# Moving the gate-bias constant setup (index and language-id casts, bias scaling) from the Vector queue to the GpSimd queue

A Trainium2 kernel in raw Bass, reviewed for correctness before it was run.

## The reference

~~~python
import numpy as np
import jax
import jax.numpy as jnp
def _softmax(x, axis=-1):
    return jax.nn.softmax(x, axis=axis)
def _gelu(x):
    return jax.nn.gelu(x, approximate=True)
def _silu(x):
    return jax.nn.silu(x)
def _sigmoid(x):
    return jax.nn.sigmoid(x)
def _layernorm(x, axis=-1, eps=1e-05):
    m = jnp.mean(x, axis=axis, keepdims=True)
    v = jnp.var(x, axis=axis, keepdims=True)
    return (x - m) / jnp.sqrt(v + eps)
def _scatter_add(tgt, idx, src, axis=0):
    return tgt.at[idx].add(src)
def _segment_sum(src, seg, n):
    return jax.ops.segment_sum(src, seg, n)
kernel_name = 'mk_cond_resid_d2_seqx_r4_52c477'
def setup_inputs(seed: int=0):
    np.random.seed(seed)
    _w = jnp.asarray
    def _rec_inputs():
        import jax
        import jax.numpy as jnp
        _rk = jax.random.key(seed)
        x = -0.000125 + 0.9999 * jax.random.normal(jax.random.fold_in(_rk, 1), (8, 256, 1024), jnp.float32)
        _lenS = 256 - jax.random.randint(jax.random.fold_in(_rk, 7), (8,), 0, max(1, 256 // 4) + 1, jnp.int32)
        _lenS2 = 256 - jax.random.randint(jax.random.fold_in(_rk, 8), (8,), 0, max(1, 256 // 4) + 1, jnp.int32)
        itok_B_0_7 = jax.random.randint(jax.random.fold_in(_rk, 11), (8,), 0, 8, jnp.int32)
        itok_B_0_15 = jax.random.randint(jax.random.fold_in(_rk, 12), (8,), 0, 16, jnp.int32)
        return (x, itok_B_0_7, itok_B_0_15)
    x, itok_B_0_7, itok_B_0_15 = _rec_inputs()
    def _L0_cond_setup():
        import jax, jax.numpy as jnp
        import numpy as np
        TOP_K = 2
        LANG_BIAS = 5.0
        SCALING = 32.0 / 16.0
        LANGUAGE_PAD_ID = -1
        key = jax.random.key(seed)
        ks = jax.random.split(key, 6)
        B, T, D, O, E, R = (4, 512, 1024, 1024, 8, 16)
        x = jax.random.normal(ks[0], (B, T, D), dtype=jnp.float32)
        language_ids = jax.random.randint(ks[1], (B,), 0, E).astype(jnp.int64)
        W = jax.random.normal(ks[2], (O, D), dtype=jnp.float32) * (1.0 / np.sqrt(D))
        Wr = jax.random.normal(ks[3], (E, D), dtype=jnp.float32) * (1.0 / np.sqrt(D))
        A = jax.random.normal(ks[4], (E, R, D), dtype=jnp.float32) * (1.0 / np.sqrt(D))
        Bm = jax.random.normal(ks[5], (O, R), dtype=jnp.float32) * 0.0
        Bm = jnp.broadcast_to(Bm, (E, O, R)) + jax.random.normal(ks[5], (E, O, R), dtype=jnp.float32) * 0.02
        return {'x': x, 'language_ids': language_ids, 'W': W, 'Wr': Wr, 'A': A, 'B': Bm}
    _L0_cond_all = _L0_cond_setup()
    _L0_cond_in = {k: v for k, v in _L0_cond_all.items() if k in ('W', 'Wr', 'A', 'B')}
    del _L0_cond_all
    def _L1_cond_setup():
        import jax, jax.numpy as jnp
        import numpy as np
        MAX_LORAS = 16
        IN, OUT = (1024, 1024)
        B, S = (8, 512)
        key = jax.random.key(seed)
        k1, k2, k3 = jax.random.split(key, 3)
        x = jax.random.normal(k1, (B, S, IN), dtype=jnp.float32)
        adapter_ids = jax.random.randint(k2, (B,), 0, MAX_LORAS)
        weight = jax.random.normal(k3, (MAX_LORAS, OUT, IN), dtype=jnp.float32) * 0.02
        return {'x': x, 'adapter_ids': adapter_ids, 'weight': weight}
    _L1_cond_all = _L1_cond_setup()
    _L1_cond_in = {k: v for k, v in _L1_cond_all.items() if k in ('weight',)}
    del _L1_cond_all
    return {'x': x, 'itok_B_0_7': itok_B_0_7, 'itok_B_0_15': itok_B_0_15, 'L0_cond_W': _L0_cond_in['W'], 'L0_cond_Wr': _L0_cond_in['Wr'], 'L0_cond_A': _L0_cond_in['A'], 'L0_cond_B': _L0_cond_in['B'], 'L1_cond_weight': _L1_cond_in['weight']}
def reference(x, itok_B_0_7, itok_B_0_15, L0_cond_W, L0_cond_Wr, L0_cond_A, L0_cond_B, L1_cond_weight):
    import jax
    import jax.numpy as jnp
    def _L0_cond_ref(x, language_ids, W, Wr, A, B):
        import jax, jax.numpy as jnp
        import numpy as np
        TOP_K = 2
        LANG_BIAS = 5.0
        SCALING = 32.0 / 16.0
        LANGUAGE_PAD_ID = -1
        base = jnp.einsum('btd,od->bto', x, W)
        E = Wr.shape[0]
        logits = jnp.einsum('btd,ed->bte', x.astype(jnp.float32), Wr.astype(jnp.float32))
        expert_targets = language_ids
        valid = expert_targets >= 0
        tgt = jnp.where(valid, expert_targets, 0)
        bias = jax.nn.one_hot(tgt, E, dtype=logits.dtype) * LANG_BIAS
        bias = jnp.where(valid[:, None], bias, 0.0)
        logits = logits + bias[:, None, :]
        topw, topi = jax.lax.top_k(logits, TOP_K)
        weights = jax.nn.softmax(topw, axis=-1)
        gates = jnp.sum(jax.nn.one_hot(topi, E, dtype=weights.dtype) * weights[..., None], axis=-2)
        gates = gates.astype(x.dtype)
        h = jnp.einsum('btd,erd->bter', x, A)
        lora_out = jnp.einsum('bter,bte,eor->bto', h, gates, B)
        return base + SCALING * lora_out
    def _L1_cond_ref(x, adapter_ids, weight):
        import jax, jax.numpy as jnp
        import numpy as np
        MAX_LORAS = 16
        IN, OUT = (1024, 1024)
        B, S = (8, 512)
        w = weight[adapter_ids]
        return jnp.einsum('bsi,boi->bso', x, w)
    x = x + _L0_cond_ref(x, itok_B_0_7, L0_cond_W, L0_cond_Wr, L0_cond_A, L0_cond_B)
    x = x + _L1_cond_ref(x, itok_B_0_15, L1_cond_weight)
    return x
_drawn_inputs = setup_inputs
def setup_inputs(seed=0):
    import zlib
    import numpy as np
    out = dict(_drawn_inputs(seed))
    spreads = {}
    factors = {'L0_cond_Wr': 4.977}
    for name, (base, spread) in spreads.items():
        noise = np.random.default_rng([zlib.crc32(name.encode()), seed]).standard_normal(out[name].shape)
        drawn = base * np.exp(spread * noise) if base else spread * noise
        out[name] = jnp.asarray(drawn.astype(out[name].dtype))
    for name, factor in factors.items():
        out[name] = (out[name] * factor).astype(out[name].dtype)
    return out
~~~

## The kernel before

This version passed the check below.

Parts that the change does not touch are left out, as marked.

~~~python
import concourse.bass as bass
from concourse import mybir
from contextlib import ExitStack
def cond_resid_kernel(nc, x, lang_ids, adapter_ids, w0, wr, a, b, w1, out):
    F32 = mybir.dt.float32
    F32R = mybir.dt.float32r
    I32 = mybir.dt.int32
    U32 = mybir.dt.uint32
    ALU = mybir.AluOpType
    ACT = mybir.ActivationFunctionType
    NB, T, D = x.shape
    E, R, _ = a.shape
    NA = w1.shape[0]
    P = 128
    Q = 4
    S = P // Q
    DQ = D // Q
    M = D // P
    HM = M // 2
    HALF = 512
    XT = HALF // P
    TT = T // P
    SPANS = NB * T // (2 * HALF)
    ER = E * R
    FC = ER + E
    LANG_BIAS = 5.0
    SCALING = 2.0
    GATE_STEPS = 10
    WARM = 32
    FILL = 8
    assert ER == P and M == 8 and T == 2 * P and SPANS == 2 and HALF == HM * P
    ORDER = (1, 2, 6, 7, 5, 4, 3)
    AT = {i: j for j, i in enumerate(ORDER)}
    QUARTERS = ("11", "22", "21", "12")
    ADDED = ("11", "22", "12")
# ... lines 36 to 42 left out
    GROUPS = 3
    NW1 = NB * M
    L1_OUTS = NB * 2 * TT
    OUTS = 4
    KEPT = 4
    RAW = 3
    RAW1 = 5
    EARLY = 9
    EARLY_TURNS = 8
    LOADS = ([x_item(0, 0, 0), x_item(0, 0, 1), ("a",), x_item(0, 0, 2), x_item(0, 0, 3)] +
             [("w", m) for m in range(HM)] + [x_item(0, 1, t) for t in range(XT)] + [("w", m) for m in range(HM, M)] + [("b",)] +
             [x_item(1, h, t) for h in range(2) for t in range(XT)])
    N_LOADS = len(LOADS)
    FRONT = 7
    SLOT = {item: k if k < FRONT else (k - FRONT) % RAW for k, item in enumerate(LOADS)}
    for n in range(NW1):
        SLOT["w1", n] = (N_LOADS - FRONT + n) % RAW if n < EARLY else (n - EARLY + RAW) % RAW1
    ALL_LOADS = LOADS + [("w1", n) for n in range(NW1)]
    TURN_AT = {item: k for k, item in enumerate(ALL_LOADS)}
    FILLS, BEFORE = {}, {}
    for s in range(FRONT):
        here = [item for item in ALL_LOADS if SLOT[item] == s]
        for k, item in enumerate(here):
            FILLS[item] = k + 1
            BEFORE[item] = here[k - 1] if k else None
    PIECES = [("xt", t) for t in range(XT)] + [("wt", r) for r in range(HM)]
    PIECES += [("x", 0, 6, t) for t in range(XT)] + [("u", 6, r) for r in range(HM)]
# ... lines 70 to 75 left out
    PIECE_AT = {p: k for k, p in enumerate(PIECES)}
    RING = 8
    UNITS = []
# ... lines 79 to 84 left out
    UNIT_AT = {u: n for n, u in enumerate(UNITS)}
# ... lines 86 to 90 left out
    x1_kept = nc.dram_tensor("x1_kept", [NB, P, M, T], F32, kind="Internal").ap()
    ctx = ExitStack()
    with ctx:
        def sb(name, shape, dt=F32):
            return ctx.enter_context(nc.sbuf_tensor(name, shape, dt))
        def sem(name):
            return ctx.enter_context(nc.semaphore(name))
        OP = HM * HALF
        W_SHAPE, X_SHAPE, RING_SHAPE = [P, 10 * OP], [P, M, D], [P, RING, HALF]
        with nc.sbuf_tensor("weights_f32", W_SHAPE, F32) as weights_f, \
                nc.sbuf_tensor("turned_w_f32", X_SHAPE, F32) as turned_wf, \
                nc.sbuf_tensor("tokens_f32", X_SHAPE, F32) as tokens_f, \
                nc.sbuf_tensor("ring_f32", RING_SHAPE, F32) as ring_f:
# ... lines 104 to 114 left out
        ident = sb("ident", [P, P])
        iota_i = sb("iota_i", [P, E], I32)
        iota_f = sb("iota_f", [P, E])
        lang_i = sb("lang_i", [P, NB], I32)
        lang_f = sb("lang_f", [P, NB])
        bias = sb("bias", [P, NB, E])
        adapters = sb("adapters", [1, NB], I32)
        GT = 2 * XT
# ... lines 123 to 131 left out
        banks = ctx.enter_context(nc.psum_tensor("banks", [P, 8, HALF], F32))
        PLACES = ("1h", "1l", "2h", "2l", "6l", "4h", "7h", "5h", "6h", "3h")
# ... lines 134 to 189 left out
            if i in (1, 2):
                return quarter_x(0, (HM if i == 2 else 0) + k), unit(s, i, k, 0), unit(s, i, k, 1)
            src = unit(s, i, k, 1, ring_f) if i == 6 else own_place(i, k, tokens_f)
            return src, x_part(s, i, k, 0), x_part(s, i, k, 1)
        def main_bank(s, r):
            return banks[:, (4 * s + r) % 8, :]
        def side_bank(s, r):
            return banks[:, (4 * s + 4 + r) % 8, :]
        def feature_bank(s, h, t):
            return (0 if s else 4) + 2 * h + t // 2
        def features_of(s, h):
            at = feature_bank(s, h, 0)
            return banks[:, at:at + 2, 0:2 * FC]
        def gT_ps(s):
            at = 0 if s else 4
            return banks[:, at:at + 2, :]
        def kept_slot(e):
            return stage[:].rearrange("p a (b f) -> p (a b) f", b=2)[:, e % KEPT]
        wr_raw = sums2[:, 0, 0:2 * P]
        spare = stage[:].rearrange("p s f -> p (s f)")
        h_all = spare[:, 0:GT * FC].rearrange("p (j f) -> p j f", j=GT)
        def scratch(k):
            at = GT * FC + k * GT * E
            return spare[:, at:at + GT * E].rearrange("p (j e) -> p j e", j=GT)
        logits, top, hot1, hot2, gates = (scratch(k) for k in range(5))
        raw_loaded = [sem(f"raw_loaded{s}") for s in range(FRONT)]
        wr_loaded = sem("wr_loaded")
        lang_loaded = sem("lang_loaded")
        adapters_loaded = sem("adapters_loaded")
        wr_zeroed = sem("wr_zeroed")
        consts = sem("consts")
        ones_added = sem("ones_added")
        transposed = sem("transposed")
        fac_done = sem("fac_done")
        setup = sem("setup")
        t1_done = sem("t1_done")
        t2_done = sem("t2_done")
        t3_done = sem("t3_done")
        t4_done = sem("t4_done")
        s1_done = sem("s1_done")
        s2_done = sem("s2_done")
        s3_done = sem("s3_done")
        s4_done = sem("s4_done")
        bd_summed = sem("bd_summed")
        hi_done = sem("hi_done")
        lo_done = sem("lo_done")
        steps = sem("steps")
        featured = sem("featured")
        h_copied = sem("h_copied")
        gate_steps = sem("gate_steps")
        drop_ready = sem("drop_ready")
        second_ready = sem("second_ready")
        gated_ready = sem("gated_ready")
        gT_turned = sem("gT_turned")
        gT_hi_done = sem("gT_hi_done")
        gT_done = sem("gT_done")
        lora_done = sem("lora_done")
        p1_copied = sem("p1_copied")
        p1_added = sem("p1_added")
        u2_copied = sem("u2_copied")
        u3_copied = sem("u3_copied")
        summed_up = sem("summed_up")
        c21_copied = sem("c21_copied")
        kept = [sem(f"kept{s}") for s in range(KEPT)]
        x1_hi_done = sem("x1_hi_done")
        x1_ready = sem("x1_ready")
        x1_loaded = [sem(f"x1_loaded{s}") for s in range(2)]
        w1_hi_done = sem("w1_hi_done")
        w1_ready = sem("w1_ready")
        l1_ready = sem("l1_ready")
        l1_copied = sem("l1_copied")
        stored = [sem(f"stored{s}") for s in range(OUTS)]
        def quarter_at(s, quarter, r):
            return 16 * s + HM * QUARTERS.index(quarter) + r
        def added_at(s, quarter, r):
            return 12 * s + HM * ADDED.index(quarter) + r
        def featured_at(s, h, t):
            return GT * s + XT * h + t
        def w1_part(g, low):
            if g % GROUPS == 2:
                return turned_w[:, HM * low:HM * (low + 1)].rearrange("p s (m f) -> p (s m) f", m=2)
            at = 4 * OP * (g % GROUPS) + 2 * OP * low
            return weights[:, at:at + 2 * OP].rearrange("p (m f) -> p m f", m=M)
        def w1_dest(n, low):
            return w1_part(n // HM, low)[:, :, (n % HM) * P:(n % HM + 1) * P]
        W1_TURNS = 4
        TURN_SLOT = [n % 2 if n < EARLY_TURNS else (n - EARLY_TURNS + 2) % W1_TURNS for n in range(NW1)]
        TURN_BEFORE = [max((k for k in range(n) if TURN_SLOT[k] == TURN_SLOT[n]), default=None) for n in range(NW1)]
        def w1_turn(n):
            at = 8 * OP + TURN_SLOT[n] * D
            return weights_f[:, at:at + D]
        def x1_place(row, low, of=tokens):
            at = (row % 2) * XT + (0 if low else 2)
            return of[:, at:at + 2]
        def x1_landed(row):
            if row == 0:
                return x1_place(row, 1, tokens_f)
            if row == 1:
                return turned_wf[:, HM:HM + 2]
            return stage[:] if row % 2 == 0 else sums2[:].rearrange("p (s a) f -> p s (a f)", s=2)
        def x1_part(row, low):
            return x1_place(row, low).rearrange("p s (m f) -> p (s m) f", m=HM)
        def raw_tile(slot):
            return raw[:, slot] if slot < RAW else ring_f[:, 2 * (slot - RAW):2 * (slot - RAW) + 2]\
                .rearrange("p s f -> p (s f)")
        def l1_bank(o):
            return banks[:, (o + 4) % 8, :]
        def fill(engine, item, rows, parts=range(Q)):
            s = SLOT[item]
            for c in parts:
                engine.dma_start(raw_tile(s)[c * S:(c + 1) * S, :].rearrange("p (q j) -> p q j", q=Q),
                                 rows[:, :, c * DQ:(c + 1) * DQ]).then_inc(raw_loaded[s], 16)
        def rows_of(item):
            if item[0] == "a":
                return a_rows[:, :].rearrange("(q s) d -> s q d", s=S)
            if item[0] == "x":
                t0 = item[1] * 2 * HALF + item[2] * HALF + item[3] * P
                return x_rows[t0:t0 + P, :].rearrange("(q s) d -> s q d", s=S)
            return w0.rearrange("(q m s) d -> m s q d", m=M, s=S)[item[1]]
        block = ctx.enter_context(nc.Block())
        @block.sync
        def _(sp):
            def load(item):
                if BEFORE[item]:
                    sp.wait_ge(transposed, TURN_AT[BEFORE[item]] + 1)
                if item[0] == "b":
                    for c in range(Q):
                        sp.dma_start(raw_tile(SLOT[item])[c * S:(c + 1) * S, :].rearrange("p (e f) -> p e f", e=E // Q),
                                     b_pairs[c]).then_inc(raw_loaded[SLOT[item]], 16)
                else:
                    fill(sp, item, rows_of(item))
            def load_w1(n):
                item = ("w1", n)
                if BEFORE[item] in LOADS[:FRONT]:
                    sp.wait_ge(steps, product_end(1, 3))
                else:
                    sp.wait_ge(transposed, TURN_AT[BEFORE[item]] + 1)
                fill(sp, item, w1_rows[bass.ds(ids[n // M] * D, D), :].rearrange("(q m s) d -> m s q d", m=M, s=S)[n % M])
            for item in LOADS[:2]:
                fill(sp, item, rows_of(item), (0, 1))
            for item in LOADS[2:]:
                load(item)
            sp.wait_ge(adapters_loaded, 16)
            ids = [sp.value_load(adapters[0:1, r:r + 1], min_val=0, max_val=NA - 1) for r in range(NB)]
            for n in range(NW1):
                load_w1(n)
        @block.gpsimd
        def _(pool):
            nc.gpsimd.memset(wr_raw, 0.0).then_inc(wr_zeroed, 1)
            nc.gpsimd.memset(ident[:], 0.0).then_inc(consts, 1)
            nc.gpsimd.iota(iota_i[:], [[1, E]], base=0, channel_multiplier=0).then_inc(consts, 1)
            pool.wait_ge(consts, 1)
            nc.gpsimd.affine_select(out=ident[:], in_=ident[:], compare_op=ALU.not_equal, fill=1.0, base=0,
                                    pattern=[[-1, P]], channel_multiplier=1).then_inc(consts, 1)
            pool.wait_ge(consts, 3)
            def add_ones(item):
                m = item[1] % M
                spot = raw_tile(SLOT[item]).rearrange("p (q j) -> p q j", q=Q)[:, :, m * S:(m + 1) * S]
                pool.wait_ge(raw_loaded[SLOT[item]], FILLS[item] * (Q * 16))
                nc.gpsimd.tensor_tensor(spot, spot, ident[:].rearrange("p (q j) -> p q j", q=Q), ALU.add)\
                    .then_inc(ones_added, 1)
            def make_t1(t):
                pool.wait_ge(transposed, TURN_AT[x_item(0, 1, t)] + 1)
                pool.wait_ge(featured, featured_at(0, 0, t) + 1)
                if t == 0:
                    pool.wait_ge(lo_done, PIECE_AT["wt", HM - 1] + 1)
                else:
                    pool.wait_ge(t2_done, t)
                nc.gpsimd.tensor_tensor(half_x(0, t, 0), half_x(1, t, 0), half_x(0, t, 0), ALU.subtract)\
                    .then_inc(t1_done, 1)
            def make_s3(r):
                pool.wait_ge(transposed, TURN_AT["w", HM + r] + 1)
                pool.wait_ge(lo_done, PIECE_AT["wt", r] + 1)
                if r == 0:
                    pool.wait_ge(t2_done, XT)
                else:
                    pool.wait_ge(s2_done, r)
                a11, a21 = quarter_w(7, r), quarter_w(5, r)
                nc.gpsimd.tensor_tensor(a11, a11, a21, ALU.subtract).then_inc(s3_done, 1)
            for m in range(HM):
                add_ones(("w", m))
            make_t1(0)
            make_t1(1)
            make_t1(2)
            add_ones(("w", HM))
            make_t1(3)
            for r in range(1, HM):
                add_ones(("w", HM + r))
                make_s3(r - 1)
            def make_s1(r):
                pool.wait_ge(gate_steps, GATE_STEPS)
                a21, a22 = quarter_w(5, r), quarter_w(4, r)
                nc.gpsimd.tensor_tensor(a21, a21, a22, ALU.add).then_inc(s1_done, 1)
            for r in range(HM):
                make_s1(r)
            for n in range(NW1):
                add_ones(("w1", n))
        @block.vector
        def _(dve):
            def turn(item):
                src = raw_tile(SLOT[item])
                if item[0] == "w":
                    dve.wait_ge(ones_added, item[1] + 1)
                    dst = turned_wf[:, item[1]]
                else:
                    dve.wait_ge(raw_loaded[SLOT[item]], FILLS[item] * (Q * 16))
                if item[0] == "b":
                    dve.wait_ge(steps, product_end(0, 2))
                    nc.vector.transpose(b_turned.rearrange("p (m q k) -> p k q m", m=M, q=Q),
                                        src.rearrange("p (e k r) -> p k e r", e=E // Q, r=R)).then_inc(transposed, 1)
                    return
                if item[0] == "a":
                    nc.vector.transpose(fac[:, :, 0:ER].rearrange("p m (q s) -> p q m s", q=Q),
                                        src.rearrange("p (q m j) -> p q m j", q=Q, m=M)).then_inc(transposed, 1)
                    return
                if item[0] == "x":
                    if item[1] == 1:
                        dve.wait_ge(steps, product_end(0, 3 if item[2] else 4))
                    dst = tokens_f[:, item[2] * XT + item[3]]
                nc.vector.transpose(dst.rearrange("p (m q s) -> p q m s", m=M, q=Q),
                                    src.rearrange("p (q m j) -> p q m j", q=Q, m=M)).then_inc(transposed, 1)
            def low(p):
                dve.wait_ge(hi_done, PIECE_AT[p] + 1)
                if p[0] == "u" and p[1] == 4:
                    dve.wait_ge(s1_done, p[2] + 1)
                if p[0] == "u" and p[1] == 7:
                    dve.wait_ge(s2_done, p[2] + 1)
                if p[0] == "x" and p[2] == 3:
                    dve.wait_ge(t3_done, (p[1] + 1) * XT)
                _, high_part, low_part = sides(p)
                nc.vector.tensor_tensor(low_part, sides(p)[0], high_part.bitcast(F32), ALU.subtract).then_inc(lo_done, 1)
            def lows(kind, *which):
                for r in range(HM):
                    low((kind, *which, r))
            def make_t1(s, t):
                dve.wait_ge(transposed, TURN_AT[x_item(s, 1, t)] + 1)
                dve.wait_ge(featured, featured_at(s, 0, t) + 1)
                dve.wait_ge(lo_done, PIECE_AT[("x", 1, 1, HM - 1) if s else ("xt", t)] + 1)
                nc.vector.tensor_tensor(half_x(0, t, 0), half_x(1, t, 0), half_x(0, t, 0), ALU.subtract)\
                    .then_inc(t1_done, 1)
            def make_t2(s, k):
                if s == 0:
                    dve.wait_ge(t1_done, k + 1)
                    dst, b22, t1 = t2_early[:, :, k * P:(k + 1) * P], half_x(1, k, 1), half_x(0, k, 0)
                    b22, t1 = (v.rearrange("p (m f) -> p m f", m=HM) for v in (b22, t1))
                else:
                    dve.wait_ge(t1_done, 2 * XT)
                    dve.wait_ge(steps, k_end(*UNITS[UNIT_AT[1, 6, k, 1] - RING][0:3]))
                    dst, b22, t1 = unit(1, 6, k, 1, ring_f), quarter_x(1, HM + k), quarter_x(0, k)
                nc.vector.tensor_tensor(dst, b22, t1, ALU.subtract).then_inc(t2_done, 1)
            def make_t3(s, t):
                dve.wait_ge(featured, featured_at(s, 1, t) + 1)
                dve.wait_ge(t1_done, s * XT + t + 1)
                nc.vector.tensor_tensor(half_x(1, t, 0), half_x(1, t, 1), half_x(1, t, 0), ALU.subtract)\
                    .then_inc(t3_done, 1)
            def make_t4(s, k):
                dve.wait_ge(t2_done, s * HM + k + 1)
                if s == 0:
                    b21 = half_x(0, k, 1).rearrange("p (m f) -> p m f", m=HM)
                    t2 = t2_early[:, :, k * P:(k + 1) * P]
                else:
                    b21, t2 = quarter_x(0, HM + k), unit(1, 6, k, 1, ring_f)
                nc.vector.tensor_tensor(b21, b21, t2, ALU.subtract).then_inc(t4_done, 1)
            def sum_bd():
                nc.vector.tensor_tensor(bd_sum, b_turned[:, 0:HALF], b_turned[:, HALF:D], ALU.subtract)\
                    .then_inc(bd_summed, 1)
            def make_s4(r):
                dve.wait_ge(s2_done, r + 1)
                a12 = quarter_w(3, r)
                nc.vector.tensor_tensor(a12, a12, s2_sum(r), ALU.subtract).then_inc(s4_done, 1)
            def make_s3(r):
                dve.wait_ge(transposed, TURN_AT["w", HM + r] + 1)
                dve.wait_ge(lo_done, PIECE_AT["wt", r] + 1)
                a11, a21 = quarter_w(7, r), quarter_w(5, r)
                nc.vector.tensor_tensor(a11, a11, a21, ALU.subtract).then_inc(s3_done, 1)
            def make_s2(r):
                dve.wait_ge(s3_done, r + 1)
                nc.vector.tensor_tensor(s2_sum(r), quarter_w(4, r), quarter_w(7, r), ALU.subtract).then_inc(s2_done, 1)
            def make_gates(s):
                at = lambda step: s * GATE_STEPS + step
                dve.wait_ge(h_copied, 2 * s + 2)
                nc.vector.tensor_tensor(
                    logits.rearrange("p (r t) e -> p r t e", t=TT),
                    h_all[:, :, ER:FC].rearrange("p (r t) e -> p r t e", t=TT),
                    bias[:, s * HM:(s + 1) * HM, :].unsqueeze(2).to_broadcast([P, HM, TT, E]),
                    ALU.add).then_inc(gate_steps, 1)
                dve.wait_ge(gate_steps, at(1))
                nc.vector.tensor_reduce(largest[:], logits, mybir.AxisListType.X, ALU.max)
                for j in range(GT):
                    last_max = nc.vector.max(top[:, j, :], logits[:, j, :])
                last_max.then_inc(gate_steps, 1)
                dve.wait_ge(gate_steps, at(2))
                nc.vector.tensor_tensor(drop[:], top[:, :, 1], largest[:], ALU.subtract).then_inc(drop_ready, 1)
                for j in range(GT):
                    last_index = nc.vector.max_index(top_i[:, j, :], top[:, j, :], logits[:, j, :])
                last_index.then_inc(gate_steps, 1)
                dve.wait_ge(gate_steps, at(3))
                nc.vector.tensor_copy(pick[:], top_i[:, :, 0:2]).then_inc(gate_steps, 1)
                dve.wait_ge(second_ready, s + 1)
                nc.vector.tensor_scalar(total[:], second[:], 1.0, None, ALU.add).then_inc(gate_steps, 1)
                dve.wait_ge(gate_steps, at(5))
                for hot, place in ((hot1, 0), (hot2, 1)):
                    nc.vector.tensor_tensor(hot, iota_f[:].unsqueeze(1).to_broadcast([P, GT, E]),
                                            pick[:, :, place:place + 1].to_broadcast([P, GT, E]), ALU.is_equal)
                nc.vector.reciprocal(share[:], total[:]).then_inc(gate_steps, 1)
                dve.wait_ge(gate_steps, at(6))
                nc.vector.tensor_scalar(gate1[:], share[:], SCALING, None, ALU.mult)
                nc.vector.scalar_tensor_tensor(out=gate2[:], in0=second[:], scalar=SCALING, in1=share[:],
                                               op0=ALU.mult, op1=ALU.mult).then_inc(gate_steps, 1)
                dve.wait_ge(gate_steps, at(7))
                for hot, gate in ((hot1, gate1), (hot2, gate2)):
                    last_hot = nc.vector.tensor_tensor(hot, hot, gate[:].unsqueeze(2).to_broadcast([P, GT, E]),
                                                       ALU.mult)
                last_hot.then_inc(gate_steps, 1)
                dve.wait_ge(gate_steps, at(8))
                nc.vector.tensor_tensor(gates, hot1, hot2, ALU.add).then_inc(gate_steps, 1)
                dve.wait_ge(gate_steps, at(9))
                h = h_all[:, :, 0:ER].rearrange("p j (e r) -> p j e r", e=E)
                nc.vector.tensor_tensor(h, h, gates.unsqueeze(3).to_broadcast([P, GT, E, R]), ALU.mult)\
                    .then_inc(gate_steps, 1)
            def gT_low(s):
                dve.wait_ge(gT_hi_done, s + 1)
                nc.vector.tensor_tensor(gT_lo[:], gT_ps(s), gT_hi[:].bitcast(F32), ALU.subtract).then_inc(gT_done, 1)
            def add_p1(s, r):
                dve.wait_ge(steps, product_end(s, 2, r))
                dve.wait_ge(p1_copied, HM * s + r + 1)
                nc.vector.tensor_tensor(sums13[:, r], side_bank(s, r), sums13[:, r], ALU.add).then_inc(p1_added, 1)
            def add_up(s, quarter, r):
                dve.wait_ge(lora_done, quarter_at(s, quarter, r) + 1)
                if quarter == "11":
                    dve.wait_ge(p1_added, HM * s + r + 1)
                elif quarter == "22":
                    dve.wait_ge(u3_copied, HM * s + r + 1)
                else:
                    dve.wait_ge(u2_copied, HM * s + r + 1)
                e = quarter_at(s, quarter, r)
                if e >= KEPT:
                    dve.wait_ge(kept[e % KEPT], e // KEPT * 16)
                part = (sums2 if quarter == "12" else sums13)[:, r]
                nc.vector.tensor_tensor(kept_slot(e), side_bank(s, r), part, ALU.add).then_inc(summed_up, 1)
            def x1_low(row):
                for j in range(2):
                    dve.wait_ge(x1_hi_done, 2 * row + j + 1)
                    nc.vector.tensor_tensor(x1_place(row, 1)[:, j], x1_landed(row)[:, j],
                                            x1_place(row, 0)[:, j].bitcast(F32), ALU.subtract).then_inc(x1_ready, 1)
            def turn_w1(n):
                item = ("w1", n)
                dve.wait_ge(ones_added, M + n + 1)
                if TURN_BEFORE[n] is not None:
                    dve.wait_ge(w1_ready, TURN_BEFORE[n] + 1)
                else:
                    dve.wait_ge(steps, product_end(1, 6 if TURN_SLOT[n] < 2 else 3))
                nc.vector.transpose(w1_turn(n).rearrange("p (m q s) -> p q m s", m=M, q=Q),
                                    raw_tile(SLOT[item]).rearrange("p (q m j) -> p q m j", q=Q, m=M))\
                    .then_inc(transposed, 1)
            def low_w1(n):
                dve.wait_ge(w1_hi_done, n + 1)
                nc.vector.tensor_tensor(w1_dest(n, 1), w1_turn(n).rearrange("p (m f) -> p m f", m=M),
                                        w1_dest(n, 0).bitcast(F32), ALU.subtract).then_inc(w1_ready, 1)
            turn(x_item(0, 0, 0))
            turn(x_item(0, 0, 1))
            low(("xt", 0))
            turn(("a",))
            dve.wait_ge(wr_loaded, Q * 16)
            nc.vector.transpose(fac[:, :, ER:ER + S], wr_raw.rearrange("p (m j) -> p m j", m=M)).then_inc(fac_done, 1)
            low(("xt", 1))
            turn(x_item(0, 0, 2))
            turn(x_item(0, 0, 3))
            low(("xt", 2))
            dve.wait_ge(consts, 3)
            nc.vector.tensor_copy(iota_f[:], iota_i[:]).then_inc(setup, 1)
            dve.wait_ge(lang_loaded, 16)
            nc.vector.tensor_copy(lang_f[:], lang_i[:]).then_inc(setup, 1)
            turn(("w", 0))
            low(("xt", 3))
            dve.wait_ge(setup, 2)
            nc.vector.tensor_tensor(bias[:], iota_f[:].unsqueeze(1).to_broadcast([P, NB, E]),
                                    lang_f[:].unsqueeze(2).to_broadcast([P, NB, E]), ALU.is_equal).then_inc(setup, 1)
            turn(("w", 1))
            low(("wt", 0))
            dve.wait_ge(setup, 3)
            nc.vector.tensor_scalar(bias[:], bias[:], LANG_BIAS, None, ALU.mult).then_inc(setup, 1)
            turn(("w", 2))
            low(("wt", 1))
            turn(("w", 3))
            low(("wt", 2))
            turn(x_item(0, 1, 0))
            low(("wt", 3))
            turn(x_item(0, 1, 1))
            make_t2(0, 0)
            turn(x_item(0, 1, 2))
            low(("x", 0, 6, 0))
            make_t2(0, 1)
            turn(x_item(0, 1, 3))
            low(("x", 0, 6, 1))
            make_t2(0, 2)
            turn(("w", 4))
            low(("x", 0, 6, 2))
            make_t2(0, 3)
            turn(("w", 5))
            low(("x", 0, 6, 3))
            make_s2(0)
            turn(("w", 6))
            low(("u", 6, 0))
            make_s2(1)
            turn(("w", 7))
            low(("u", 6, 1))
            make_s2(2)
            dve.wait_ge(s3_done, HM - 1)
            make_s3(3)
            make_s2(3)
            low(("u", 6, 2))
            for t in range(XT):
                make_t3(0, t)
                if t == 0:
                    low(("u", 6, 3))
            lows("u", 7)
            for r in range(HM):
                make_s4(r)
            lows("x", 0, 7)
            dve.wait_ge(setup, 4)
            make_gates(0)
            add_p1(0, 0)
            add_p1(0, 1)
            turn(("b",))
            add_p1(0, 2)
            add_p1(0, 3)
            low(("b",))
            gT_low(0)
            def span(s):
                if s == 0:
                    lows("u", 5)
                low(("x", s, 5, 0))
                for r in range(HM):
                    add_up(s, "11", r)
                low(("x", s, 5, 1))
                low(("x", s, 5, 2))
                low(("x", s, 5, 3))
                if s:
                    turn_w1(0)
                    turn_w1(1)
                    low_w1(0)
                    turn_w1(2)
                    low_w1(1)
                    turn_w1(3)
                else:
                    sum_bd()
                    for t in range(XT):
                        make_t4(0, t)
                    low(("bd",))
                    lows("u", 4)
                lows("x", s, 4)
                if s:
                    low_w1(2)
                    turn_w1(4)
                    low_w1(3)
                    turn_w1(5)
                for r in range(HM):
                    add_up(s, "22", r)
                if s == 0:
                    lows("u", 3)
                lows("x", s, 3)
                if s == 0:
                    for t in range(XT):
                        turn(x_item(1, 0, t))
                else:
                    low_w1(4)
                    turn_w1(6)
                    low_w1(5)
                    turn_w1(7)
                    low_w1(6)
                    low_w1(7)
            span(0)
            low(("x", 1, 1, 0))
            low(("x", 1, 1, 1))
            turn(x_item(1, 1, 0))
            for r in range(HM):
                add_up(0, "12", r)
            for t in range(1, XT):
                turn(x_item(1, 1, t))
            low(("x", 1, 1, 2))
            low(("x", 1, 1, 3))
            for t in range(XT):
                make_t1(1, t)
            make_gates(1)
            for t in range(XT):
                make_t3(1, t)
            lows("x", 1, 2)
            for k in range(HM):
                make_t2(1, k)
                make_t4(1, k)
                if k:
                    low(("x", 1, 6, k - 1))
            low(("x", 1, 6, 3))
            for r in range(HM):
                add_p1(1, r)
            lows("x", 1, 7)
            gT_low(1)
            span(1)
            x1_low(0)
            for r in range(HM):
                add_up(1, "12", r)
            x1_low(1)
            turn_w1(8)
            turn_w1(9)
            low_w1(8)
            for n in range(10, NW1):
                turn_w1(n)
                low_w1(n - 1)
                if n > M + 2 and n % M == 2:
                    x1_low(n // M)
            low_w1(NW1 - 1)
        @block.scalar
        def _(act):
            for item in LOADS[:2]:
                fill(act, item, rows_of(item), (2, 3))
            act.wait_ge(wr_zeroed, 1)
            for c in range(Q):
                act.dma_start(wr_raw[c * S:c * S + E, :], wr[:, c * DQ:(c + 1) * DQ]).then_inc(wr_loaded, 16)
            act.dma_start(lang_i[:], lang_ids.partition_broadcast(P)).then_inc(lang_loaded, 16)
            act.dma_start(adapters[:], adapter_ids.unsqueeze(0)).then_inc(adapters_loaded, 16)
            def high(p):
                kind = p[0]
                if kind == "xt":
                    act.wait_ge(transposed, TURN_AT[x_item(0, 0, p[1])] + 1)
                elif kind == "wt":
                    act.wait_ge(transposed, TURN_AT["w", p[1]] + 1)
                elif kind == "b":
                    act.wait_ge(transposed, TURN_AT["b",] + 1)
                elif kind == "bd":
                    act.wait_ge(bd_summed, 1)
                elif kind == "u":
                    _, i, r = p
                    if i == 6:
                        act.wait_ge(s2_done, r + 1)
                        act.wait_ge(steps, product_end(0, 1))
                    elif i == 7:
# ... lines 727 to 942 left out
        def _(pe):
            pe.wait_ge(consts, 3)
            for _ in range(WARM):
                nc.tensor.matmul(banks[:, 0, 0:P], ident[:], ident[:], start=True, stop=True)
# ... lines 947 to 1004 left out
            def span(s):
                product(s, 6, lambda r: pe.wait_ge(p1_copied, HM * s + r + 1), False, main_bank)
                product(s, 7, lambda r: pe.wait_ge(u2_copied, HM * s + r + 1), False, main_bank, range(2))
                turn_gated(s)
                product(s, 7, None, False, main_bank, range(2, HM))
                pe.wait_ge(gT_done, s + 1)
                pe.wait_ge(lo_done, PIECE_AT["b",] + 1)
# ... lines 1012 to 1055 left out
_INS = ['x', 'itok_B_0_7', 'itok_B_0_15', 'L0_cond_W', 'L0_cond_Wr', 'L0_cond_A', 'L0_cond_B', 'L1_cond_weight']
_OUTS = [((8, 256, 1024), 'float32')]
def kernel(**inputs):
# ... lines 1059 to 1064 left out
    for name in _INS:
        a = _np.ascontiguousarray(inputs[name])
        arrays[f"in_{name}_dram"] = a
        args.append(nc.dram_tensor(f"in_{name}_dram", a.shape, _mybir.dt.from_np(a.dtype), kind="ExternalInput").ap())
    for i, (shape, dtype) in enumerate(_OUTS):
        dt = _mybir.dt.from_np(_np.dtype(dtype))
        args.append(nc.dram_tensor(f"out_{i}_dram", shape, dt, kind="ExternalOutput").ap())
# ... lines 1072 to 1076 left out
~~~

## The change

The Vector engine carries the busiest queue in the opening phase, so three small setup steps are handed to GpSimd, which is idle early on. GpSimd casts `iota_i` and `lang_i` to float and later multiplies the one-hot `bias` by `LANG_BIAS`. The Vector engine keeps only the `is_equal` comparison between them. The `setup` semaphore still counts the same four steps, so the wait before the gates is unchanged.

~~~diff
--- before.py
+++ after.py
@@ -341,8 +341,13 @@
             pool.wait_ge(consts, 1)
             nc.gpsimd.affine_select(out=ident[:], in_=ident[:], compare_op=ALU.not_equal, fill=1.0, base=0,
                                     pattern=[[-1, P]], channel_multiplier=1).then_inc(consts, 1)
             pool.wait_ge(consts, 3)
+            nc.gpsimd.tensor_copy(iota_f[:], iota_i[:]).then_inc(setup, 1)
+            pool.wait_ge(lang_loaded, 16)
+            nc.gpsimd.tensor_copy(lang_f[:], lang_i[:]).then_inc(setup, 1)
+            pool.wait_ge(setup, 3)
+            nc.gpsimd.tensor_scalar(bias[:], bias[:], LANG_BIAS, None, ALU.mult).then_inc(setup, 1)
             def add_ones(item):
                 m = item[1] % M
                 spot = raw_tile(SLOT[item]).rearrange("p (q j) -> p q j", q=Q)[:, :, m * S:(m + 1) * S]
                 pool.wait_ge(raw_loaded[SLOT[item]], FILLS[item] * (Q * 16))
@@ -555,21 +560,15 @@
             low(("xt", 1))
             turn(x_item(0, 0, 2))
             turn(x_item(0, 0, 3))
             low(("xt", 2))
-            dve.wait_ge(consts, 3)
-            nc.vector.tensor_copy(iota_f[:], iota_i[:]).then_inc(setup, 1)
-            dve.wait_ge(lang_loaded, 16)
-            nc.vector.tensor_copy(lang_f[:], lang_i[:]).then_inc(setup, 1)
             turn(("w", 0))
             low(("xt", 3))
             dve.wait_ge(setup, 2)
             nc.vector.tensor_tensor(bias[:], iota_f[:].unsqueeze(1).to_broadcast([P, NB, E]),
                                     lang_f[:].unsqueeze(2).to_broadcast([P, NB, E]), ALU.is_equal).then_inc(setup, 1)
             turn(("w", 1))
             low(("wt", 0))
-            dve.wait_ge(setup, 3)
-            nc.vector.tensor_scalar(bias[:], bias[:], LANG_BIAS, None, ALU.mult).then_inc(setup, 1)
             turn(("w", 2))
             low(("wt", 1))
             turn(("w", 3))
             low(("wt", 2))
~~~

## The check

The check is the build for the chip, then a run in the instruction-level simulator with its race detector on. The run must end, and the outputs must be finite and agree with the reference within bounds. The ways it can end:

A. it passes
B. a data race: two accesses to the same memory (SBUF, PSUM or DRAM) that nothing orders, a PSUM bank conflict among them
C. a semaphore race: a wait that different increments can meet, or an increment or clear that is not ordered with a wait and can change what the wait sees
D. deadlock or hang: instructions wait on each other for ever, whether the build finds the cycle, the simulator stops, or the run times out
E. NaN or inf turns up in an output or on the way
F. wrong values: finite, but they differ from the reference by more than the check allows
G. a read of memory that was never written or still holds another tile's data, or an access out of bounds
H. the build refuses the kernel: no space, an operand or instruction that the hardware rules do not allow, or a check of the builder such as low-precision accumulation
I. the chip stops the program with an error

## The review, before the run

**Counts on `setup`.** There are four increments, as before: two GpSimd copies, the Vector `is_equal`, and the GpSimd `tensor_scalar`. The waits are `dve.wait_ge(setup, 2)`, `pool.wait_ge(setup, 3)` and `dve.wait_ge(setup, 4)` before `make_gates(0)`. Each threshold can be met by only one set of increments, so this is not a semaphore race.

**Data ordering of the moved operations.**
- `iota_i` is written under `consts`, and the copy follows `pool.wait_ge(consts, 3)`. Safe.
- `lang_i` is covered by `pool.wait_ge(lang_loaded, 16)`. The scalar queue issues that DMA after `act.wait_ge(wr_zeroed, 1)`, which the first GpSimd instruction satisfies. No cycle there.
- `iota_f` and `lang_f` are read on Vector after `setup` reaches 2. Safe.
- `bias` is written on Vector, scaled on GpSimd after `setup` reaches 3, and read after 4. Safe.

**Operands.** All tensors are in SBUF, so GpSimd's lack of PSUM access does not matter. An int32-to-fp32 copy and an immediate multiply are ordinary elementwise work. Values are small integers times 5.0, so the numerics are unchanged.

**Queue order across the two engines.** This deserves the least trust. Each engine runs its own stream in order, and the new `pool.wait_ge(setup, 3)` sits in front of every `add_ones`.

The GpSimd stream after the constants is now:
1. copy to `iota_f`, `setup` = 1;
2. copy to `lang_f`, `setup` = 2;
3. `pool.wait_ge(setup, 3)`;
4. scale `bias`, `setup` = 4;
5. `for m in range(HM): add_ones(("w", m))`, which raises `ones_added`.

The Vector stream in the same stretch is:
1. `turn(x_item(0, 0, 3))`, `low(("xt", 2))`;
2. `turn(("w", 0))`, which for a "w" item begins with `dve.wait_ge(ones_added, item[1] + 1)`, that is `ones_added >= 1`;
3. `low(("xt", 3))`;
4. `dve.wait_ge(setup, 2)` and the `is_equal` into `bias`, which gives `setup` its third increment.

Vector cannot pass step 2 until GpSimd runs `add_ones(("w", 0))`. GpSimd cannot reach that call until Vector's step 4 raises `setup` to 3. Each waits for an instruction that stands behind the other's wait.

Could another increment break the cycle? In the code shown, `ones_added` is raised only inside `add_ones`, and every call to it comes after the new wait. The first two `setup` increments are both GpSimd's and the third is Vector's. A hidden extra increment of `setup` would have made the earlier version's waits at 2, 3 and 4 wrong, and that version passed.

The earlier version had no such cycle. All four `setup` steps were on Vector and GpSimd never waited on `setup`, so `add_ones(("w", 0))` needed only its loaded data and GpSimd's own constants.

**State at the stop.** `setup` stays at 2 and `ones_added` at 0. `transposed` stays at 5: x tiles 0 and 1, `a`, x tiles 2 and 3. The load queue gets as far as x item (0,1,1). That item reuses the slot of `("w", 2)` and needs `transposed >= 8`, so it stalls too. Scalar and Tensor then run out of inputs. Nothing reaches the output.

**Could something else fail first?** Before the stop, the only new accesses are the two copies, both ordered above. No uninitialised read or race precedes the cycle. A builder refusal of `nc.gpsimd.tensor_scalar` is the only small competitor.

Moving the scaling after the first `add_ones(("w", 0))`, or moving the `is_equal` ahead of `turn(("w", 0))`, would remove the cycle.

Chances: A 1%, B 1%, C 1%, D 94%, E 0%, F 0%, G 1%, H 2%, I 0%.

Forecast: D

## The result

The version deadlocked.

~~~text
DeadlockException: Deadlock detected!
simulate(): machine quiescent with 69 timeline(s) still parked — deadlock:
  core 0 I-1618: parked on SemWait { wait: SyncWait { sync_type: semaphore, id: 115, ant_name: Some("setup"), wait_mode: sem_ge_imm, wait_value: Some(3), wait_reg: None }, receive_overhead_ns: 35 }
  core 0 I-1620: parked on DeviceAcquire { device: Engine { engine: Pool, component: WAIT_STAGE }, role: OTHER, parts: DeviceParts { mask: 65535, mode: 0 } }
  core 0 I-1622: parked on DeviceAcquire { device: Engine { engine: Pool, component: WAIT_STAGE }, role: OTHER, parts: DeviceParts { mask: 65535, mode: 0 } }
  core 0 I-1624: parked on DeviceAcquire { device: Engine { engine: Pool, component: WAIT_STAGE }, role: OTHER, parts: DeviceParts { mask: 65535, mode: 0 } }
  core 0 I-1626: parked on DeviceAcquire { device: Engine { engine: Pool, component: WAIT_STAGE }, role: OTHER, parts: DeviceParts { mask: 65535, mode: 0 } }
  core 0 I-1629: parked on DeviceAcquire { device: Engine { engine: Pool, component: WAIT_STAGE }, role: OTHER, parts: DeviceParts { mask: 65535, mode: 0 } }
  core 0 I-1820: parked on SemWait { wait: SyncWait { sync_type: semaphore, id: 112, ant_name: Some("ones_added"), wait_mode: sem_ge_imm, wait_value: Some(1), wait_reg: None }, receive_overhead_ns: 7 }
  core 0 I-1822: parked on DeviceAcquire { device: Engine { engine: DVE, component: WAIT_STAGE }, role: OTHER, parts: DeviceParts { mask: 65535, mode: 0 } }
  core 0 I-1824: parked on DeviceAcquire { device: Engine { engine: DVE, component: WAIT_STAGE }, role: OTHER, parts: DeviceParts { mask: 65535, mode: 0 } }
  core 0 I-1826: parked on DeviceAcquire { device: Engine { engine: DVE, component: WAIT_STAGE }, role: OTHER, parts: DeviceParts { mask: 65535, mode: 0 } }
  core 0 I-1828: parked on DeviceAcquire { device: Engine { engine: DVE, component: WAIT_STAGE }, role: OTHER, parts: DeviceParts { mask: 65535, mode: 0 } }
  core 0 I-1830: parked on DeviceAcquire { device: Engine { engine: DVE, component: WAIT_STAGE }, role: OTHER, parts: DeviceParts { mask: 65535, mode: 0 } }
  core 0 I-1832: parked on DeviceAcquire { device: Engine { engine: DVE, component: WAIT_STAGE }, role: OTHER, parts: DeviceParts { mask: 65535, mode: 0 } }
  core 0 I-1834: parked on DeviceAcquire { device: Engine { engine: DVE, component: WAIT_STAGE }, role: OTHER, parts: DeviceParts { mask: 65535, mode: 0 } }
  core 0 I-1836: parked on DeviceAcquire { device: Engine { engine: DVE, component: WAIT_STAGE }, role: OTHER, parts: DeviceParts { mask: 65535, mode: 0 } }
[cut]
~~~

## The repair

A later version passed the same check. Against the failing version:

~~~diff
--- before.py
+++ after.py
@@ -554,24 +554,24 @@
             turn(x_item(0, 0, 0))
             turn(x_item(0, 0, 1))
             low(("xt", 0))
             turn(("a",))
             dve.wait_ge(wr_loaded, Q * 16)
             nc.vector.transpose(fac[:, :, ER:ER + S], wr_raw.rearrange("p (m j) -> p m j", m=M)).then_inc(fac_done, 1)
             low(("xt", 1))
             turn(x_item(0, 0, 2))
             turn(x_item(0, 0, 3))
+            dve.wait_ge(setup, 2)
+            nc.vector.tensor_tensor(bias[:], iota_f[:].unsqueeze(1).to_broadcast([P, NB, E]),
+                                    lang_f[:].unsqueeze(2).to_broadcast([P, NB, E]), ALU.is_equal).then_inc(setup, 1)
             low(("xt", 2))
             turn(("w", 0))
             low(("xt", 3))
-            dve.wait_ge(setup, 2)
-            nc.vector.tensor_tensor(bias[:], iota_f[:].unsqueeze(1).to_broadcast([P, NB, E]),
-                                    lang_f[:].unsqueeze(2).to_broadcast([P, NB, E]), ALU.is_equal).then_inc(setup, 1)
             turn(("w", 1))
             low(("wt", 0))
             turn(("w", 2))
             low(("wt", 1))
             turn(("w", 3))
             low(("wt", 2))
             turn(x_item(0, 1, 0))
             low(("wt", 3))
             turn(x_item(0, 1, 1))
~~~

## Which parts matter

Each of these was run through the same check:

- only the part of the repair at lines 563 to 563 (from `low(("xt", 2))`) of the failing version: gave wrong values ("output 0 (8, 256, 1024): relative error 5.478e-02 (under 2e-2 is asked for); farthest at (1, 50, 761): 1.3647892475128174 for 2.4990222454071045")
- only the part of the repair at lines 566 to 568 (from `dve.wait_ge(setup, 2)`) of the failing version: deadlocked, as before

## Why

**The lines.** The change placed this pair in the GpSimd stream ahead of every `add_ones` call:

`pool.wait_ge(setup, 3)`
`nc.gpsimd.tensor_scalar(bias[:], bias[:], LANG_BIAS, None, ALU.mult).then_inc(setup, 1)`

It left the comparison that supplies the third `setup` increment on Vector, behind `turn(("w", 0))`.

**GpSimd, in code order.** The copy into `iota_f` takes `setup` to 1. The copy into `lang_f` takes it to 2. Then comes the wait for 3, then the scaling, and only then `add_ones(("w", m))`, the first call that raises `ones_added`.

**Vector, in code order.** After `low(("xt", 2))` comes `turn(("w", 0))`. For a "w" item it starts with `dve.wait_ge(ones_added, item[1] + 1)`, which is `ones_added` at least 1. Behind it stand `low(("xt", 3))`, `dve.wait_ge(setup, 2)` and the `is_equal`, which would take `setup` to 3.

So GpSimd waits at `setup` 3 for Vector's `is_equal`. Vector waits at `ones_added` 1 for GpSimd's first `add_ones`. Each holder stands behind its own engine's wait, so neither can run.

**The message.** I-1618 is parked on `setup` with value 3, and in the code shown only the new GpSimd wait asks for that value. I-1820 is parked on `ones_added` with value 1. In the code shown only `turn(("w", 0))` asks for 1: the other weights ask for 2 to 8, and `turn_w1` asks for at least 9. The other printed entries are Pool and DVE instructions parked at `WAIT_STAGE`.

**The repair.** It moves `dve.wait_ge(setup, 2)` and the `is_equal` ahead of `low(("xt", 2))`, and so ahead of `turn(("w", 0))`. Of GpSimd's work the comparison then needs only the two copies, and those depend on `consts`, `lang_loaded` and nothing from this part of Vector. `setup` reaches 3, GpSimd scales `bias`, and `add_ones` can run. The cycle is removed, not hidden, and the four increments keep their meaning.

**What the part runs decide.**
- Only the insertion at line 563: the run ended, so the early comparison is what breaks the deadlock. The values were wrong (relative error 5.478e-02 against 2e-2). By the code, the old comparison still stands after `turn(("w", 0))`. That transpose waits for an `add_ones` placed after the scaling, so the second `is_equal` overwrites the scaled `bias` with an unscaled one-hot: 1 where 5 is meant.
- Only the deletion at lines 566 to 568: it deadlocked. No comparison remains, so `setup` stops at 2.

Both halves are therefore needed: the insertion cures the hang, and the deletion keeps the comparison from running twice. Crossing `low(("xt", 2))` is not required by the cycle; a move to just before `turn(("w", 0))` is not run.

**Not settled.** The listing is cut, so most of the 69 parked timelines are not shown. No run printed `bias` in the wrong-value case, so the overwrite is read from the code.

## On a chip

The fault would hang a chip as well: the two waits are ordinary semaphore waits in two in-order streams, and neither increment can ever be issued. The Trainium skill's page "Debugging Trainium Hangs" lists an unsatisfiable set of dependencies or semaphore waits among the causes of kernel hangs, and its "PSUM — Partial Sum Buffer" page calls the Vector and GpSimd queues strict FIFO. No chip run is shown.

## The review in hindsight

The review was right in both letter and cause. The deciding step was to write both streams in order and note that `turn(("w", 0))` hides a wait: "which for a "w" item begins with `dve.wait_ge(ones_added, item[1] + 1)`". The call site in the Vector list shows no semaphore, so a check of the `setup` counts alone, which do come to four, would have passed the change.

It then asked whether any other increment could open the cycle, and closed that by noting that every `add_ones` call shown comes after the new wait and that the third `setup` increment is Vector's. The two parked waits, `setup` at 3 and `ones_added` at 1, are the ones it named.

Of its two suggested cures, moving the `is_equal` ahead of `turn(("w", 0))` is what the repair does, one step earlier still. The other, scaling after the first `add_ones(("w", 0))`, is not run. Its figure of 5 for `transposed` agrees with the code, though the printed part of the message does not confirm it.

It did not say that the old comparison must be removed when the new one is placed. "Moving" implies that, and the run of the insertion alone shows that a copy left behind gives wrong values.

## What to carry to other kernels

When a step moves from one engine's queue to another, matching semaphore totals are not enough: list both queues in order and ask what stands behind each new wait. A new wait can delay everything after it on that engine, here every `add_ones`, so check that the engine being waited for needs none of it, directly or through a third engine, before its own increment. Open the helper functions while doing so, since a call such as `turn(...)` may begin with a wait. When the cure is to reorder a write, remove the old copy, or it may run again over the finished value.
